# A change to a kernel

A Trainium2 kernel in raw Bass. Each change is traced through the code before it is run; then its result is given, and at the end why.

## The inputs

From the reference program:

~~~python
kernel_name = 'mk_xattn_ffn_d1_seqx_r2_b9f7f2'
~~~

The reference program's inputs, by name, type and shape:

~~~text
x: float32 [2, 2048, 512]
ctx_1024: float32 [2, 128, 512]
mask_Bx1xS2_bk0: bool [2, 1, 128]
L0_xattn_W_Q: float32 [512, 512]
L0_xattn_W_K: float32 [512, 512]
L0_xattn_W_V: float32 [512, 512]
L0_xattn_W_O: float32 [512, 512]
L0_ffn_weight: float32 [512, 512]
L0_ffn_bias: float32 [512]
~~~

## The kernel

This version passes the check below. Parts that the changes do not touch are left out, as marked.

~~~python
from contextlib import ExitStack
import numpy as np
import concourse.bass as bass
from concourse import mybir
F32 = mybir.dt.float32
F32R = mybir.dt.float32r
U8 = mybir.dt.uint8
U32 = mybir.dt.uint32
ALU = mybir.AluOpType
ACT = mybir.ActivationFunctionType
AX_X = mybir.AxisListType.X
P = 128
HEADS = 16
QBLOCK = 32
FP6_MAX = 7.5
EPS_LN = 1e-5
EPS_SCALE = 1e-30
EXP_MASK = 0x7F800000
MAGIC = 1.5 * 2.0 ** 20
TIE = 1.5 * 2.0 ** -22
MASKED = -30000.0
def attention_ffn(nc, x, ctx, mask, w_q, w_k, w_v, w_o, w_f, bias, out):
    B, S, D = x.shape
    NKEY = ctx.shape[1]
    assert NKEY == P and D == 512 and B == 2
    KC = D // P
    DH = D // HEADS
    HPC = P // DH
    TILES = 4
    TOK = TILES * P
    BLOCKS = B * S // TOK
    SCALE = 1.0 / float(np.sqrt(np.float32(DH)))
    VW = DH + 1
    NB = D // QBLOCK
    STACK = 3 * DH + 1
    Q_BANK = (1, 0, 0, 1)
    WO_BANK = (0, 1, 0, 1)
    FF_BANK = (0, 1, 0, 1)
# ... lines 39 to 41 left out
    with ExitStack() as es:
        def sb(name, shape, dt=F32):
            return es.enter_context(nc.sbuf_tensor(name, shape, dt))
        def sem(name):
            return es.enter_context(nc.semaphore(name))
        wq = [sb(f"wq_{s}", [P, KC, D], F32R) for s in ("hi", "lo")]
        wo = [sb(f"wo_{s}", [P, KC, D], F32R) for s in ("hi", "lo")]
        wf = [sb(f"wf_{s}", [P, KC, D], F32R) for s in ("hi", "lo")]
# ... lines 50 to 54 left out
        x_in = sb("x_in", [P, TILES, D])
        xn = sb("xn", [P, 2, D])
        xnT = [sb(f"xnT_{s}", [P, KC, TOK], F32R) for s in ("hi", "lo")]
        qT = [sb(f"qT_{s}", [P, KC, TOK], F32R) for s in ("hi", "lo")]
# ... lines 59 to 61 left out
        probs = sb("probs", [P, 2 * HPC, TOK])
        rsum = sb("rsum", [P, 2, 2 * HPC])
        attn = sb("attn", [P, TILES, D])
        attnT = [sb(f"attnT_{s}", [P, KC, P], F32R) for s in ("hi", "lo")]
        x_res = sb("x_res", [P, 2, D])
        x1 = sb("x1", [P, TILES, D])
        xq = sb("xq", [P, D])
        tq = sb("tq", [P, D])
        mg = sb("mg", [P, D])
        xd = sb("xd", [P, D])
        xdT = [sb(f"xdT_{s}", [P, KC, P], F32R) for s in ("hi", "lo")]
        stats = sb("stats", [P, 2, TILES, 6])
        mv = sb("mv", [P, 2, TILES, 2])
        veps = sb("veps", [P, 2, TILES])
        rstd = sb("rstd", [P, 2, TILES])
        mhalf = sb("mhalf", [P, TILES])
        amax = sb("amax", [P, NB])
        scl = sb("scl", [P, NB])
        rscl = sb("rscl", [P, NB])
        m_row = sb("m_row", [P, B, P], U8)
        m_col = sb("m_col", [P, B], U8)
        w_kv = probs
        w_stage = attn
        ctx_sb = xn
        ctxT = x1[:, B:2 * B, :]
        kT = attnT
        m_rowf = x1[:, 0, P:2 * P]
        v_rowf = x1[:, 0, 2 * P:3 * P]
        pick = x1[:, 0:B, 0:P]
# ... lines 91 to 94 left out
        bank = [es.enter_context(nc.psum_tensor(f"bank{i}", [P, 512], F32)) for i in range(8)]
        bank_tf = bank[0]
        bank_tb = bank[1]
        bank_g = bank[2:4]
        bank_s = bank[4:6]
        bank_m = bank[6:8]
        def banks4(b):
            return b[:].rearrange("p (k t) -> p k t", k=KC)
        mask_in = sem("mask_in")
# ... lines 104 to 115 left out
        ctxT_full = sem("ctxT_full")
# ... lines 117 to 127 left out
        x_full = sem("x_full")
        f_stat = sem("f_stat")
        f_var = sem("f_var")
        f_rstd = sem("f_rstd")
        xn_ready = sem("xn_ready")
        t1_full = sem("t1_full")
        xnT_hi = sem("xnT_hi")
        xnT_ready = sem("xnT_ready")
# ... lines 136 to 150 left out
        attnT_hi = sem("attnT_hi")
        attnT_ready = sem("attnT_ready")
        x_res_full = [sem(f"x_res_full{i}") for i in range(2)]
        wo_full = sem("wo_full")
        x1_ready = sem("x1_ready")
        b_stat = sem("b_stat")
        b_var = sem("b_var")
        b_rstd = sem("b_rstd")
        x1b_ready = sem("x1b_ready")
        xq_ready = sem("xq_ready")
        amax_ready = sem("amax_ready")
        scl_ready = sem("scl_ready")
        rscl_ready = sem("rscl_ready")
        tq_ready = sem("tq_ready")
# ... lines 165 to 168 left out
        xd_ready = sem("xd_ready")
# ... lines 170 to 174 left out
        stored = [sem(f"stored{i}") for i in range(TILES)]
        block = es.enter_context(nc.Block())
        ORDER = [
            "f load", "o t2 2", "o nrm 0", "b mx 3 0", "o wo 2", "o rnd 0", "o nrm 1", "o t2 3", "b mx 0 1",
            "o wo 3", "o t3 0", "o rnd 1", "o nrm 2", "b mx 1 1", "o ff 0", "b mx 2 1", "f ln", "o t3 1",
            "o rnd 2", "o nrm 3", "b mx 3 1", "o ff 1", "b mt", "f t1 0", "o t3 2", "o rnd 3", "f t1 1", "f t1 2",
            "f t1 3", "o ff 2", "f q 0", "b st 0", "o t3 3", "b st 1", "f q 1", "b st 2", "b pv 0", "b st 3",
            "o ff 3", "b st 4", "b pv 1", "b st 5", "f q 2", "b st 6", "b pv 2", "b st 7", "f q 3", "b pv 3",
            "f mx 0 0", "b t2 0", "f mx 1 0", "b wo 0", "b t2 1", "f mx 2 0", "b wo 1",
        ]
        def run(eng, stages, weights=None):
            def step(fb, bb, ob):
                for stage in ORDER:
                    side, what, *i = stage.split()
                    blk = {"f": fb, "b": bb, "o": ob}[side]
                    if blk is not None and what in stages:
                        stages[what](*blk, *map(int, i))
            step((0, 0, 0), None, None)
            if weights:
                weights()
            step((1, 0, 1), (0, 0, 0), None)
            with eng.Fori(0, BLOCKS // 2 - 1) as n:
                step((2 * n + 2, n + 1, 0), (2 * n + 1, n, 1), (2 * n, n, 0))
                step((2 * n + 3, n + 1, 1), (2 * n + 2, n + 1, 0), (2 * n + 1, n, 1))
            last = BLOCKS // 2 - 1
            step(None, (BLOCKS - 1, last, 1), (BLOCKS - 2, last, 0))
            step(None, None, (BLOCKS - 1, last, 1))
        def last_block(b):
            return isinstance(b, int) and b == BLOCKS - 1
        def wait_apart(eng, begun, *waits):
            waits = [(on, v if isinstance(v, int) else eng.to_reg(v)) for on, v in waits]
            eng.wait_ge(begun, 1)
            for on, v in waits:
                eng.wait_ge(on, v)
        @block.sync
        def _(sp):
            for b in range(B):
                sp.dma_start(m_col[:, b:b + 1], mask[b].rearrange("o k -> k o")).then_inc(mask_in, 16)
                sp.dma_start(m_row[:, b, :], mask[b].to_broadcast([P, P])).then_inc(mask_in, 16)
            for b in range(B):
                sp.dma_start(ctx_sb[:, b, :], ctx[b]).then_inc(ctx_in, 16)
            for i, w in enumerate((w_k, w_v)):
                sp.dma_start(w_kv[:, i * KC:(i + 1) * KC, :], w.rearrange("(k p) n -> p k n", p=P)).then_inc(wkv_in, 16)
            sp.dma_start(w_stage[:], w_q.rearrange("(k p) n -> p k n", p=P)).then_inc(wq_in, 16)
            sp.dma_start(bias_all[:], bias.rearrange("(o n) -> o n", o=1).to_broadcast([P, D])).then_inc(bias_in, 16)
            def load(b, n, bt):
                if isinstance(b, int) and b == 0:
                    sp.dma_start(x_in[:], x_blk[n, bt]).then_inc(x_full, 16)
                    for kb in range(B):
                        sp.wait_ge(k_lo, KC * (kb + 1))
                        for r, part in enumerate((0, 0, 1)):
                            for j in range(HPC):
                                sp.dma_start(k_stack[r * DH:(r + 1) * DH, kb, j:HEADS:HPC, :].bitcast(F32),
                                             kT[part][j * DH:(j + 1) * DH, :, :].bitcast(F32)).then_inc(k_stacked, 16)
                    return
                wait_apart(sp, x_full, (xn_ready, TILES * b))
                sp.dma_start(x_in[:], x_blk[n, bt]).then_inc(x_full, 16)
            def q(b, n, bt, c):
                if c % 2 == 0:
                    return
                st_done = HEADS * b - (HEADS // 2 if c == 1 else 0)
                wait_apart(sp, x_full, (qT_ready, KC * b + c + 1), *([] if isinstance(b, int) and b == 0 else
                                                                     [(st_full, st_done)]))
                for r, part in enumerate((0, 1, 0)):
                    for j in range(HPC):
                        sp.dma_start(q_stack[r * DH:(r + 1) * DH, (c - 1) * HPC + j:(c + 1) * HPC:HPC, :].bitcast(F32),
                                     qT[part][j * DH:(j + 1) * DH, c - 1:c + 1, :].bitcast(F32)).then_inc(
                                         q_stacked[c // 2], 16)
            def mt(b, n, bt):
                wait_apart(sp, x_full, (negmax_ready, b + 1))
                sp.dma_start(q_stack[3 * DH:STACK, :, :].bitcast(F32), neg_max[:, :].bitcast(F32)).then_inc(max_stacked, 16)
            def res(b, n, bt, i):
                wait_apart(sp, x_full, (x1_ready, TILES * b + i - 1 if i > 1 else TILES * b))
                sp.dma_start(x_res[:, i % 2, :], x_tile[n, bt, i]).then_inc(x_res_full[i % 2], 16)
            def pv(b, n, bt, g):
                if g < 2:
                    res(b, n, bt, g)
            def t2(b, n, bt, i):
                if i > 1:
                    res(b, n, bt, i)
            def ff(b, n, bt, i):
                wait_apart(sp, x_full, (o_ready, TILES * b + i + 1))
                sp.dma_start(out_tile[n, bt, i], x1[:, i, :]).then_inc(stored[i], 16)
            def weights():
                sp.wait_ge(w_lo, 1)
                sp.dma_start(w_stage[:], w_o.rearrange("(k p) n -> p k n", p=P)).then_inc(wo_in, 16)
                sp.wait_ge(w_lo, 2)
                sp.dma_start(w_stage[:], w_f.rearrange("(i p) n -> p i n", p=P)).then_inc(wf_in, 16)
            run(sp, {"load": load, "q": q, "mt": mt, "pv": pv, "t2": t2, "ff": ff}, weights)
            for i in range(TILES):
                sp.wait_ge(stored[i], 16 * BLOCKS)
        @block.gpsimd
        def _(pool):
            nc.gpsimd.memset(ident[:], 0.0).then_inc(const_raw, 1)
            nc.gpsimd.memset(upper[:], 1.0).then_inc(const_raw, 1)
            nc.gpsimd.memset(mhalf[:], -0.5).then_inc(const_raw, 1)
            pool.wait_ge(const_raw, 3)
            nc.gpsimd.memset(k_stack[3 * DH:STACK].bitcast(F32), 1.0).then_inc(const_raw, 1)
            pool.wait_ge(const_raw, 4)
            nc.gpsimd.memset(v_ones[:, :, :, DH:VW], 1.0).then_inc(const_raw, 1)
            pool.wait_ge(const_raw, 5)
            nc.gpsimd.affine_select(out=ident[:], in_=ident[:], compare_op=ALU.not_equal, fill=1.0, base=0,
                                    pattern=[[-1, P]], channel_multiplier=1).then_inc(const_ready, 1)
            nc.gpsimd.affine_select(out=upper[:], in_=upper[:], compare_op=ALU.is_gt, fill=0.0, base=0,
                                    pattern=[[1, P]], channel_multiplier=-1).then_inc(const_ready, 1)
            def per_block(t, v):
                return v[:].rearrange("p (n o) -> p n o", o=1).to_broadcast([P, NB, QBLOCK])
            def blocks(t):
                return t[:].rearrange("p (n e) -> p n e", e=QBLOCK)
            def over_scales(m):
                pool.wait_ge(rscl_ready, m + 1)
                pool.wait_ge(xd_ready, m)
                nc.gpsimd.tensor_tensor(blocks(tq), blocks(xq), per_block(tq, rscl), ALU.mult).then_inc(tq_ready, 1)
            def times_scales(m):
                pool.wait_ge(sum_ready, m + 1)
                nc.gpsimd.tensor_tensor(tq[:], tq[:], mg[:], ALU.subtract).then_inc(grid_ready, 1)
                pool.wait_ge(grid_ready, m + 1)
                pool.wait_ge(t3_full, m)
                nc.gpsimd.tensor_tensor(blocks(xd), blocks(tq), per_block(tq, scl), ALU.mult).then_inc(xd_ready, 1)
            def ln(b, n, bt):
                pool.wait_ge(f_var, b + 1)
                nc.gpsimd.tensor_tensor(rstd[:, 0, :], veps[:, 0, :], mhalf[:], ALU.pow).then_inc(f_rstd, 1)
            def wo_(b, n, bt, i):
                pool.wait_ge(b_var, TILES * b + i + 1)
                nc.gpsimd.tensor_tensor(rstd[:, 1, i:i + 1], veps[:, 1, i:i + 1], mhalf[:, 0:1],
                                        ALU.pow).then_inc(b_rstd, 1)
            def nrm(b, n, bt, i):
                over_scales(TILES * b + i + KC)
                nc.gpsimd.tensor_tensor(x1[:, i, :], x1[:, i, :], bias_all[:], ALU.add).then_inc(x1b_ready, 1)
            def rnd(b, n, bt, i):
                times_scales(TILES * b + i + KC)
            def weights():
                for i in range(KC):
                    over_scales(i)
                    times_scales(i)
                pool.wait_ge(bias_in, 16)
            run(pool, {"ln": ln, "wo": wo_, "nrm": nrm, "rnd": rnd}, weights)
        @block.scalar
        def _(act):
            def copy(dst, src, ready, scale=1.0):
                nc.scalar.activation(dst, src, ACT.Copy, scale=scale).then_inc(ready, 1)
            for b in range(B):
                for c in range(KC):
                    act.wait_ge(k_full, KC * b + c + 1)
                    if b and c == 0:
                        act.wait_ge(k_stacked, 16 * 3 * HPC)
                    copy(kT[0][:, c, :], bank_g[c % 2][:, 0:P], k_hi)
            act.wait_ge(wq_in, 16)
            copy(wq[0][:], w_stage[:], w_hi)
            def t1(b, n, bt, i):
                act.wait_ge(q_full, KC * b)
                act.wait_ge(t1_full, TILES * b + i + 1)
                copy(xnT[0][:, :, i * P:(i + 1) * P], banks4(bank_tf), xnT_hi)
            def q(b, n, bt, c):
                act.wait_ge(q_stacked[c // 2], 16 * 3 * HPC * b)
                act.wait_ge(q_full, KC * b + c + 1)
                copy(qT[0][:, c, :], bank_g[Q_BANK[c]][:], qT_hi)
            def mt(b, n, bt):
                act.wait_ge(max_stacked, 16 * b)
                act.wait_ge(mt_full, b + 1)
                copy(neg_max[:, :], bank_tf[0:HEADS, :], negmax_ready, scale=-1.0)
            def st(b, n, bt, pair):
                g = 2 * pair // HPC
                act.wait_ge(pv_full, 2 * (KC * b + g - 1) if g > 1 else 2 * KC * b)
                for h in range(2 * pair, 2 * pair + 2):
                    act.wait_ge(st_full, HEADS * b + h + 1)
                    nc.scalar.activation(probs[:, h % (2 * HPC), :], bank_s[h % 2][:], ACT.Exp,
                                         bias=mask_bias[:, bt:bt + 1], scale=SCALE).then_inc(probs_ready, 1)
            def t2(b, n, bt, i):
                act.wait_ge(wo_full, TILES * b + i)
                act.wait_ge(t2_full, TILES * b + i + 1)
                copy(attnT[0][:], banks4(bank_tf), attnT_hi)
            def t3(b, n, bt, i):
                act.wait_ge(ff_full, TILES * b + i)
                act.wait_ge(t3_full, TILES * b + i + 1 + KC)
                copy(xdT[0][:], banks4(bank_tb), xdT_hi)
            def weights():
                act.wait_ge(wo_in, 16)
                copy(wo[0][:], w_stage[:], w_hi)
                for i in range(KC):
                    act.wait_ge(t3_full, i + 1)
                    copy(wf[0][:, :, i * P:(i + 1) * P], banks4(bank_tb), xdT_hi)
            run(act, {"t1": t1, "q": q, "mt": mt, "st": st, "t2": t2, "t3": t3}, weights)
        @block.vector
        def _(dve):
            def lo(dst, src, hi_part, ready):
                nc.vector.tensor_tensor(dst, src, hi_part.bitcast(F32), ALU.subtract).then_inc(ready, 1)
            step_count = [0]
            def mask_chain(ins):
                step_count[0] += 1
                ins.then_inc(mask_step, 1)
                dve.wait_ge(mask_step, step_count[0])
            dve.wait_ge(mask_in, 16 * 2 * B)
            mask_chain(nc.vector.tensor_copy(m_colf[:], m_col[:]))
            mask_chain(nc.vector.tensor_scalar(mask_bias[:], m_colf[:], MASKED, None, ALU.mult))
            nc.vector.tensor_scalar(v_colf[:], m_colf[:], -1.0, 1.0, ALU.mult, ALU.add).then_inc(valid_ready, 1)
            dve.wait_ge(before_full, 1)
            mask_chain(nc.vector.tensor_scalar(first[:], bank_g[0][:, 0:B], 0.0, None, ALU.is_equal))
# ... lines 373 to 380 left out
            for b in range(B):
                dve.wait_ge(ctxT_full, b + 1)
                nc.vector.tensor_copy(ctxT[:, b, :], bank_m[b][:]).then_inc(ctxT_ready, 1)
            for b in range(B):
# ... lines 385 to 389 left out
                                      bank_s[b][:].rearrange("p (h d) -> p h d", d=DH)).then_inc(v_ready, 1)
            dve.wait_ge(w_hi, 1)
            lo(wq[1][:], w_stage[:], wq[0][:], w_lo)
            def scales(m):
                nc.vector.tensor_reduce(amax[:], xq[:].rearrange("p (n e) -> p n e", e=QBLOCK), AX_X, ALU.max,
                                        apply_absolute_value=True).then_inc(amax_ready, 1)
                dve.wait_ge(amax_ready, m + 1)
                dve.wait_ge(xd_ready, m)
                nc.vector.tensor_scalar(scl[:], amax[:], 1.0 / FP6_MAX, EPS_SCALE, ALU.mult,
                                        ALU.max).then_inc(scl_ready, 1)
                dve.wait_ge(scl_ready, m + 1)
                nc.vector.reciprocal(rscl[:], scl[:]).then_inc(rscl_ready, 1)
            def round_to_grid(m):
                dve.wait_ge(tq_ready, m + 1)
                nc.vector.tensor_scalar(mg[:].bitcast(U32), tq[:].bitcast(U32), EXP_MASK, None,
                                        ALU.bitwise_and).then_inc(exp_ready, 1)
                dve.wait_ge(exp_ready, m + 1)
                nc.vector.tensor_scalar(mg[:], mg[:], 1.0, MAGIC, ALU.max, ALU.mult).then_inc(mg_ready, 1)
                dve.wait_ge(mg_ready, m + 1)
                nc.vector.scalar_tensor_tensor(tq[:], tq[:], -TIE, mg[:], ALU.add, ALU.add).then_inc(sum_ready, 1)
            def normalise(b, i):
                dve.wait_ge(t1_full, TILES * b + i - 1 if i > 1 else TILES * b)
                nc.vector.tensor_scalar(xn[:, i % 2, :], x_in[:, i, :], mv[:, 0, i, 0:1], rstd[:, 0, i:i + 1],
                                        ALU.subtract, ALU.mult).then_inc(xn_ready, 1)
            def ln(b, n, bt):
                if isinstance(b, int) and b == 0:
                    dve.wait_ge(ctxT_full, B)
                dve.wait_ge(x_full, 16 * (b + 1))
                for i in range(TILES):
                    nc.vector.bn_stats(stats[:, 0, i, :], x_in[:, i, :]).then_inc(f_stat, 1)
                wait_apart(dve, x_full, (f_stat, 2 * TILES * b + TILES))
                for i in range(TILES):
                    nc.vector.bn_aggr(mv[:, 0, i, :], stats[:, 0, i, :]).then_inc(f_stat, 1)
                dve.wait_ge(f_stat, 2 * TILES * (b + 1))
                nc.vector.tensor_scalar(veps[:, 0, :], mv[:, 0, :, 1], EPS_LN, None, ALU.add).then_inc(f_var, 1)
                dve.wait_ge(f_rstd, b + 1)
                normalise(b, 0)
                normalise(b, 1)
            def t1(b, n, bt, i):
                dve.wait_ge(xnT_hi, TILES * b + i + 1)
                lo(xnT[1][:, :, i * P:(i + 1) * P], banks4(bank_tf), xnT[0][:, :, i * P:(i + 1) * P], xnT_ready)
                if i + 2 < TILES:
                    normalise(b, i + 2)
            def q(b, n, bt, c):
                dve.wait_ge(qT_hi, KC * b + c + 1)
                lo(qT[1][:, c, :], bank_g[Q_BANK[c]][:], qT[0][:, c, :], qT_ready)
            def mx(b, n, bt, i, half):
                for g in range(2 * half, 2 * half + 2):
                    dve.wait_ge(mx_full, 2 * (2 * TILES * b + TILES * half + i) + g % 2 + 1)
                    nc.vector.tensor_reduce(row_max[:, i, g * HPC:(g + 1) * HPC],
                                            bank_s[g % 2][:].rearrange("p (h k) -> p h k", k=P), AX_X,
                                            ALU.max).then_inc(mx_ready, 1)
            def pv(b, n, bt, g):
                if g == 0:
                    dve.wait_ge(t2_full, TILES * b)
                for pair in range(2):
                    u = 2 * (KC * b + g) + pair
                    dve.wait_ge(pv_full, u + 1)
                    got = bank_m[pair][:, 0:2 * HPC * VW].rearrange("p (h w) -> p h w", w=VW)
                    nc.vector.reciprocal(rsum[:, pair, :], got[:, :, DH]).then_inc(rsum_ready, 1)
                    dve.wait_ge(rsum_ready, u + 1)
                    nc.vector.tensor_tensor(
                        attn[:, 2 * pair:2 * pair + 2, g * P:(g + 1) * P].rearrange("p i (h d) -> p i h d", d=DH),
                        got[:, :, 0:DH].rearrange("p (i h) d -> p i h d", i=2),
                        rsum[:, pair, :].rearrange("p (i h o) -> p i h o", i=2, o=1).to_broadcast([P, 2, HPC, DH]),
                        ALU.mult).then_inc(attn_ready, 1)
            def t2(b, n, bt, i):
                dve.wait_ge(attnT_hi, TILES * b + i + 1)
                lo(attnT[1][:], banks4(bank_tf), attnT[0][:], attnT_ready)
            def wo_(b, n, bt, i):
                t = TILES * b + i
                dve.wait_ge(x_res_full[i % 2], 16 * (2 * b + i // 2 + 1))
                dve.wait_ge(stored[i], 16 * b)
                dve.wait_ge(wo_full, t + 1)
                nc.vector.tensor_tensor(x1[:, i, :], bank_g[WO_BANK[i]][:], x_res[:, i % 2, :], ALU.add).then_inc(x1_ready, 1)
                dve.wait_ge(x1_ready, t + 1)
                nc.vector.bn_stats(stats[:, 1, i, :], x1[:, i, :]).then_inc(b_stat, 1)
                wait_apart(dve, x_full, (b_stat, 2 * t + 1))
                nc.vector.bn_aggr(mv[:, 1, i, :], stats[:, 1, i, :]).then_inc(b_stat, 1)
                dve.wait_ge(b_stat, 2 * t + 2)
                nc.vector.tensor_scalar(veps[:, 1, i:i + 1], mv[:, 1, i, 1:2], EPS_LN, None, ALU.add).then_inc(b_var, 1)
            def nrm(b, n, bt, i):
                t = TILES * b + i
                dve.wait_ge(b_rstd, t + 1)
                dve.wait_ge(tq_ready, t + KC)
                nc.vector.tensor_scalar(xq[:], x1[:, i, :], mv[:, 1, i, 0:1], rstd[:, 1, i:i + 1], ALU.subtract,
                                        ALU.mult).then_inc(xq_ready, 1)
                dve.wait_ge(xq_ready, t + 1)
                scales(t + KC)
            def rnd(b, n, bt, i):
                round_to_grid(TILES * b + i + KC)
            def t3(b, n, bt, i):
                dve.wait_ge(xdT_hi, TILES * b + i + KC + 1)
                lo(xdT[1][:], banks4(bank_tb), xdT[0][:], xdT_ready)
            def ff(b, n, bt, i):
                t = TILES * b + i
                dve.wait_ge(x1b_ready, t + 1)
                dve.wait_ge(ff_full, t + 1)
                nc.vector.tensor_tensor(x1[:, i, :], bank_g[FF_BANK[i]][:], x1[:, i, :],
                                        ALU.add).then_inc(o_ready, 1)
            def weights():
                dve.wait_ge(w_hi, 2)
                lo(wo[1][:], w_stage[:], wo[0][:], w_lo)
                dve.wait_ge(wf_in, 16)
                for i in range(KC):
                    dve.wait_ge(tq_ready, i)
                    nc.vector.tensor_copy(xq[:], w_stage[:, i, :]).then_inc(wf_row, 1)
                    dve.wait_ge(wf_row, i + 1)
                    scales(i)
                    round_to_grid(i)
                    dve.wait_ge(xdT_hi, i + 1)
                    lo(wf[1][:, :, i * P:(i + 1) * P], banks4(bank_tb), wf[0][:, :, i * P:(i + 1) * P], xdT_ready)
            run(dve, {"ln": ln, "t1": t1, "q": q, "mx": mx, "pv": pv, "t2": t2, "wo": wo_, "nrm": nrm, "rnd": rnd,
                      "t3": t3, "ff": ff}, weights)
        @block.tensor
        def _(pe):
            def transpose4(dst, src):
                for k in range(KC):
                    last = nc.tensor.transpose(dst[:, k * P:(k + 1) * P], src[:, k * P:(k + 1) * P], ident[:])
                return last
            def product(dst, lhs, rhs):
                terms = [(k, a, c) for k in range(KC) for a, c in ((0, 0), (0, 1), (1, 0))]
                for n, (k, a, c) in enumerate(terms):
                    last = nc.tensor.matmul(dst, lhs(a, k), rhs(c, k), start=n == 0, stop=n == len(terms) - 1)
                return last
            pe.wait_ge(const_ready, 2)
            pe.wait_ge(valid_ready, 1)
            nc.tensor.matmul(bank_g[0][:, 0:B], upper[:], v_colf[:], start=True, stop=True).then_inc(before_full, 1)
            pe.wait_ge(ctx_in, 16 * B)
            for b in range(B):
                pe.wait_ge(pick_ready, b + 1)
                for k in range(KC):
                    last = nc.tensor.matmul(bank_m[b][:, k * P:(k + 1) * P], ctx_sb[:, b, k * P:(k + 1) * P],
                                            pick[:, b, :], start=True, stop=True)
                last.then_inc(ctxT_full, 1)
            pe.wait_ge(wkv_in, 16 * 2)
            for b in range(B):
# ... lines 527 to 538 left out
            def t1(b, n, bt, i):
                pe.wait_ge(xn_ready, TILES * b + i + 1)
                if i == 0:
                    pe.wait_ge(negmax_ready, b)
                else:
                    pe.wait_ge(xnT_ready, TILES * b + i)
                transpose4(bank_tf, xn[:, i % 2, :]).then_inc(t1_full, 1)
            def q(b, n, bt, c):
                if c == 0:
                    pe.wait_ge(xnT_ready, TILES * (b + 1))
                    if isinstance(b, int) and b == 0:
                        pe.wait_ge(w_lo, 1)
                        pe.wait_ge(k_lo, KC * B)
                if c == 2:
                    pe.wait_ge(qT_ready, KC * b + 2)
                elif not isinstance(b, int):
                    pe.wait_ge(o_ready, TILES * b + (2, 3, 0, 4)[c] - 2 * TILES)
                elif c == 3:
                    pe.wait_ge(qT_ready, KC * b + 1)
                product(bank_g[Q_BANK[c]][:], lambda a, k: wq[a][:, k, c * P:(c + 1) * P],
                        lambda a, k: xnT[a][:, k, :]).then_inc(q_full, 1)
            def mx(b, n, bt, i, half):
                if i == 0:
                    pe.wait_ge(q_stacked[half], 16 * 3 * HPC * (b + 1))
                    if half == 0 and isinstance(b, int) and b < B:
                        pe.wait_ge(k_stacked, 16 * 3 * HPC * B)
                for g in range(2 * half, 2 * half + 2):
                    if i == 0 and g < 2:
                        if isinstance(b, int) and b == 0:
                            pe.wait_ge(v_ready, B)
                        else:
                            pe.wait_ge(probs_ready, HEADS * b)
                    else:
                        pe.wait_ge(mx_ready, 2 * (2 * TILES * b + TILES * half + i) + g % 2 - 1)
                    for j in range(HPC):
                        h = g * HPC + j
                        last = nc.tensor.matmul(bank_s[g % 2][:, j * P:(j + 1) * P],
                                                q_stack[0:3 * DH, h, i * P:(i + 1) * P],
                                                k_stack[0:3 * DH, bt, h, :], start=True, stop=True)
                    last.then_inc(mx_full, 1)
            def mt(b, n, bt):
                pe.wait_ge(mx_ready, KC * TILES * (b + 1))
                pe.wait_ge(attnT_ready, TILES * b)
                for i in range(TILES):
                    last = nc.tensor.transpose(bank_tf[0:HEADS, i * P:(i + 1) * P], row_max[:, i, :], ident[:])
                last.then_inc(mt_full, 1)
            def st(b, n, bt, pair):
                if pair == 0:
                    pe.wait_ge(max_stacked, 16 * (b + 1))
                for h in range(2 * pair, 2 * pair + 2):
                    pe.wait_ge(probs_ready, HEADS * b + h - 1 if h > 1 else HEADS * b)
                    nc.tensor.matmul(bank_s[h % 2][:], k_stack[0:STACK, bt, h, :], q_stack[0:STACK, h, :],
                                     start=True, stop=True).then_inc(st_full, 1)
            def pv(b, n, bt, g):
                pe.wait_ge(probs_ready, HEADS * b + (g + 1) * HPC)
                for pair in range(2):
                    if not (isinstance(b, int) and b == 0 and g == 0):
                        pe.wait_ge(attn_ready, 2 * (KC * b + g) + pair - 1)
                    for i in range(2):
                        for j in range(HPC):
                            h, at = g * HPC + j, (i * HPC + j) * VW
                            last = nc.tensor.matmul(bank_m[pair][:, at:at + VW],
                                                    probs[:, h % (2 * HPC), (2 * pair + i) * P:(2 * pair + i + 1) * P],
                                                    v_ones[:, bt, h, :], start=True, stop=True)
                    last.then_inc(pv_full, 1)
            def t2(b, n, bt, i):
                if i == 0:
                    pe.wait_ge(attn_ready, 2 * KC * (b + 1))
                    if not last_block(b):
                        pe.wait_ge(xnT_ready, TILES * (b + 2))
                else:
                    pe.wait_ge(attnT_ready, TILES * b + i)
                transpose4(bank_tf, attn[:, i, :]).then_inc(t2_full, 1)
            def wo_(b, n, bt, i):
                pe.wait_ge(attnT_ready, TILES * b + i + 1)
                if i > 1:
                    pe.wait_ge(x1_ready, TILES * b + i - 1)
                elif last_block(b):
                    pe.wait_ge(o_ready, TILES * b)
                else:
                    pe.wait_ge(qT_ready, KC * (b + 1) + i + 3)
                product(bank_g[WO_BANK[i]][:], lambda a, k: attnT[a][:, k, :], lambda a, k: wo[a][:, k, :]).then_inc(
                    wo_full, 1)
            def t3(b, n, bt, i):
                pe.wait_ge(xd_ready, KC + TILES * b + i + 1)
                pe.wait_ge(xdT_ready, KC + TILES * b + i)
                transpose4(bank_tb, xd).then_inc(t3_full, 1)
            def ff(b, n, bt, i):
                pe.wait_ge(xdT_ready, KC + TILES * b + i + 1)
                if i < 2:
                    pe.wait_ge(x1_ready, TILES * b + i + 3)
                elif i == 2:
                    pe.wait_ge(o_ready, TILES * b + 1)
                elif isinstance(b, int) and b > BLOCKS - 3:
                    pe.wait_ge(o_ready, TILES * b + 2)
                else:
                    pe.wait_ge(qT_ready, KC * (b + 2) + 1)
                product(bank_g[FF_BANK[i]][:], lambda a, k: xdT[a][:, k, :], lambda a, k: wf[a][:, k, :]).then_inc(
                    ff_full, 1)
            def weights():
                for i in range(KC):
                    pe.wait_ge(xd_ready, i + 1)
                    pe.wait_ge(xdT_ready, i)
                    transpose4(bank_tb, xd).then_inc(t3_full, 1)
                pe.wait_ge(v_ready, B)
            run(pe, {"t1": t1, "q": q, "mx": mx, "mt": mt, "st": st, "pv": pv, "t2": t2, "wo": wo_, "t3": t3,
                     "ff": ff}, weights)
_INS = ["x", "ctx_1024", "mask_Bx1xS2_bk0", "L0_xattn_W_Q", "L0_xattn_W_K", "L0_xattn_W_V", "L0_xattn_W_O",
        "L0_ffn_weight", "L0_ffn_bias"]
def kernel(**inputs):
# ... lines 649 to 652 left out
    for name in _INS:
        a = np.ascontiguousarray(inputs[name])
        arrays[f"in_{name}"] = a
        args.append(nc.dram_tensor(f"in_{name}", a.shape, mybir.dt.from_np(a.dtype), kind="ExternalInput").ap())
    out = nc.dram_tensor("out_x", args[0].shape, F32, kind="ExternalOutput").ap()
# ... lines 658 to 661 left out
~~~

## The check

Each version is built for the chip and then run in the instruction-level simulator with its race detector on. The run must end, and the outputs must be finite and agree with the reference within bounds. A version can fail by a data race, a semaphore race, a deadlock, NaN or inf, wrong values, a read of memory that it has not written, or a refusal by the build. The simulator fills memory that was never written with NaN and refuses most reads of bytes that still belong to an earlier tile.

## Change 1, to the kernel above

~~~diff
--- before.py
+++ after.py
@@ -62,7 +62,7 @@
         probs = sb("probs", [P, 2 * HPC, TOK])
         rsum = sb("rsum", [P, 2, 2 * HPC])
         attn = sb("attn", [P, TILES, D])
-        attnT = [sb(f"attnT_{s}", [P, KC, P], F32R) for s in ("hi", "lo")]
+        attnT = [sb(f"attnT_{s}", [P, 2, KC, P], F32R) for s in ("hi", "lo")]
         x_res = sb("x_res", [P, 2, D])
         x1 = sb("x1", [P, TILES, D])
         xq = sb("xq", [P, D])
@@ -73,18 +73,20 @@
         stats = sb("stats", [P, 2, TILES, 6])
         mv = sb("mv", [P, 2, TILES, 2])
         veps = sb("veps", [P, 2, TILES])
+        nmean = sb("nmean", [P, 2, TILES])
         rstd = sb("rstd", [P, 2, TILES])
+        shift = sb("shift", [P, 2, TILES])
         mhalf = sb("mhalf", [P, TILES])
         amax = sb("amax", [P, NB])
-        scl = sb("scl", [P, NB])
-        rscl = sb("rscl", [P, NB])
+        scl = sb("scl", [P, 2, NB])
+        rscl = sb("rscl", [P, 2, NB])
         m_row = sb("m_row", [P, B, P], U8)
         m_col = sb("m_col", [P, B], U8)
         w_kv = probs
         w_stage = attn
         ctx_sb = xn
         ctxT = x1[:, B:2 * B, :]
-        kT = attnT
+        kT = [t[:, 0] for t in attnT]
         m_rowf = x1[:, 0, P:2 * P]
         v_rowf = x1[:, 0, 2 * P:3 * P]
         pick = x1[:, 0:B, 0:P]
@@ -129,6 +131,7 @@
         f_stat = sem("f_stat")
         f_var = sem("f_var")
         f_rstd = sem("f_rstd")
+        f_shift = sem("f_shift")
         xn_ready = sem("xn_ready")
         t1_full = sem("t1_full")
         xnT_hi = sem("xnT_hi")
@@ -156,6 +159,7 @@
         b_stat = sem("b_stat")
         b_var = sem("b_var")
         b_rstd = sem("b_rstd")
+        b_shift = sem("b_shift")
         x1b_ready = sem("x1b_ready")
         xq_ready = sem("xq_ready")
         amax_ready = sem("amax_ready")
@@ -175,12 +179,17 @@
         stored = [sem(f"stored{i}") for i in range(TILES)]
         block = es.enter_context(nc.Block())
         ORDER = [
-            "f load", "o t2 2", "o nrm 0", "b mx 3 0", "o wo 2", "o rnd 0", "o nrm 1", "o t2 3", "b mx 0 1",
-            "o wo 3", "o t3 0", "o rnd 1", "o nrm 2", "b mx 1 1", "o ff 0", "b mx 2 1", "f ln", "o t3 1",
-            "o rnd 2", "o nrm 3", "b mx 3 1", "o ff 1", "b mt", "f t1 0", "o t3 2", "o rnd 3", "f t1 1", "f t1 2",
-            "f t1 3", "o ff 2", "f q 0", "b st 0", "o t3 3", "b st 1", "f q 1", "b st 2", "b pv 0", "b st 3",
-            "o ff 3", "b st 4", "b pv 1", "b st 5", "f q 2", "b st 6", "b pv 2", "b st 7", "f q 3", "b pv 3",
-            "f mx 0 0", "b t2 0", "f mx 1 0", "b wo 0", "b t2 1", "f mx 2 0", "b wo 1",
+            "o t2 2", "f load", "b mr 2 0", "o x1 0", "o t2l 2", "b mx 3 0", "o sc 0", "o wo 2", "b mr 3 0",
+            "o t2 3", "o x1 1", "o t2l 3", "o rnd 0", "b mx 0 1", "o sc 1", "o wo 3", "b mr 0 1", "o bi 0",
+            "o x1 2", "o t3 0", "o t3l 0", "o rnd 1", "b mx 1 1", "o bi 1", "o ff 0", "o sc 2", "o x1 3", "b mr 1 1",
+            "b mx 2 1", "o t3 1", "o t3l 1", "o rnd 2", "f ln", "o ff 1", "o sc 3", "o bi 2", "b mr 2 1",
+            "b mx 3 1", "o out 0", "f xn 0", "f xn 1", "b mr 3 1", "b mt", "o t3 2", "o rnd 3",
+            "o t3l 2", "f t1 0", "f t1l 0", "f xn 2", "f t1 1", "f t1l 1", "o out 1", "f xn 3", "o bi 3", "f t1 2", "f t1l 2",
+            "o ff 2", "f t1 3", "f t1l 3", "f q 0", "b st 0", "f ql 0", "o t3 3", "o t3l 3", "b st 1", "o out 2",
+            "f q 1", "f ql 1", "b st 2", "b pv 0", "b av 0", "b st 3", "o ff 3", "b st 4", "b pv 1", "o out 3",
+            "b av 1", "b st 5", "f q 2", "f ql 2", "b st 6", "b pv 2", "b av 2", "b st 7", "f q 3", "b pv 3",
+            "f ql 3", "b av 3", "f mx 0 0", "b t2 0", "b t2l 0", "f mr 0 0", "f mx 1 0", "b t2 1", "b wo 0",
+            "b t2l 1", "f mr 1 0", "f mx 2 0", "b wo 1",
         ]
         def run(eng, stages, weights=None):
             def step(fb, bb, ob):
@@ -252,7 +261,7 @@
             def t2(b, n, bt, i):
                 if i > 1:
                     res(b, n, bt, i)
-            def ff(b, n, bt, i):
+            def store(b, n, bt, i):
                 wait_apart(sp, x_full, (o_ready, TILES * b + i + 1))
                 sp.dma_start(out_tile[n, bt, i], x1[:, i, :]).then_inc(stored[i], 16)
             def weights():
@@ -260,7 +269,7 @@
                 sp.dma_start(w_stage[:], w_o.rearrange("(k p) n -> p k n", p=P)).then_inc(wo_in, 16)
                 sp.wait_ge(w_lo, 2)
                 sp.dma_start(w_stage[:], w_f.rearrange("(i p) n -> p i n", p=P)).then_inc(wf_in, 16)
-            run(sp, {"load": load, "q": q, "mt": mt, "pv": pv, "t2": t2, "ff": ff}, weights)
+            run(sp, {"load": load, "q": q, "mt": mt, "pv": pv, "t2": t2, "out": store}, weights)
             for i in range(TILES):
                 sp.wait_ge(stored[i], 16 * BLOCKS)
         @block.gpsimd
@@ -277,38 +286,46 @@
                                     pattern=[[-1, P]], channel_multiplier=1).then_inc(const_ready, 1)
             nc.gpsimd.affine_select(out=upper[:], in_=upper[:], compare_op=ALU.is_gt, fill=0.0, base=0,
                                     pattern=[[1, P]], channel_multiplier=-1).then_inc(const_ready, 1)
-            def per_block(t, v):
-                return v[:].rearrange("p (n o) -> p n o", o=1).to_broadcast([P, NB, QBLOCK])
+            def per_block(v):
+                return v.rearrange("p (n o) -> p n o", o=1).to_broadcast([P, NB, QBLOCK])
             def blocks(t):
                 return t[:].rearrange("p (n e) -> p n e", e=QBLOCK)
-            def over_scales(m):
+            def over_scales(m, m0):
                 pool.wait_ge(rscl_ready, m + 1)
                 pool.wait_ge(xd_ready, m)
-                nc.gpsimd.tensor_tensor(blocks(tq), blocks(xq), per_block(tq, rscl), ALU.mult).then_inc(tq_ready, 1)
-            def times_scales(m):
+                nc.gpsimd.tensor_tensor(blocks(tq), blocks(xq), per_block(rscl[:, m0 % 2, :]), ALU.mult).then_inc(
+                    tq_ready, 1)
+            def times_scales(m, m0):
                 pool.wait_ge(sum_ready, m + 1)
                 nc.gpsimd.tensor_tensor(tq[:], tq[:], mg[:], ALU.subtract).then_inc(grid_ready, 1)
                 pool.wait_ge(grid_ready, m + 1)
                 pool.wait_ge(t3_full, m)
-                nc.gpsimd.tensor_tensor(blocks(xd), blocks(tq), per_block(tq, scl), ALU.mult).then_inc(xd_ready, 1)
+                nc.gpsimd.tensor_tensor(blocks(xd), blocks(tq), per_block(scl[:, m0 % 2, :]), ALU.mult).then_inc(
+                    xd_ready, 1)
             def ln(b, n, bt):
-                pool.wait_ge(f_var, b + 1)
+                pool.wait_ge(f_var, 2 * (b + 1))
                 nc.gpsimd.tensor_tensor(rstd[:, 0, :], veps[:, 0, :], mhalf[:], ALU.pow).then_inc(f_rstd, 1)
-            def wo_(b, n, bt, i):
-                pool.wait_ge(b_var, TILES * b + i + 1)
-                nc.gpsimd.tensor_tensor(rstd[:, 1, i:i + 1], veps[:, 1, i:i + 1], mhalf[:, 0:1],
-                                        ALU.pow).then_inc(b_rstd, 1)
-            def nrm(b, n, bt, i):
-                over_scales(TILES * b + i + KC)
+                pool.wait_ge(f_rstd, b + 1)
+                nc.gpsimd.tensor_tensor(shift[:, 0, :], nmean[:, 0, :], rstd[:, 0, :], ALU.mult).then_inc(f_shift, 1)
+            def x1_(b, n, bt, i):
+                at = (slice(None), 1, slice(i, i + 1))
+                pool.wait_ge(b_var, 2 * (TILES * b + i + 1))
+                nc.gpsimd.tensor_tensor(rstd[at], veps[at], mhalf[:, 0:1], ALU.pow).then_inc(b_rstd, 1)
+                pool.wait_ge(b_rstd, TILES * b + i + 1)
+                nc.gpsimd.tensor_tensor(shift[at], nmean[at], rstd[at], ALU.mult).then_inc(b_shift, 1)
+            def sc(b, n, bt, i):
+                over_scales(TILES * b + i + KC, i)
+            def rnd(b, n, bt, i):
+                times_scales(TILES * b + i + KC, i)
+            def bi(b, n, bt, i):
+                pool.wait_ge(xq_ready, TILES * b + i + 1)
                 nc.gpsimd.tensor_tensor(x1[:, i, :], x1[:, i, :], bias_all[:], ALU.add).then_inc(x1b_ready, 1)
-            def rnd(b, n, bt, i):
-                times_scales(TILES * b + i + KC)
             def weights():
                 for i in range(KC):
-                    over_scales(i)
-                    times_scales(i)
+                    over_scales(i, i)
+                    times_scales(i, i)
                 pool.wait_ge(bias_in, 16)
-            run(pool, {"ln": ln, "wo": wo_, "nrm": nrm, "rnd": rnd}, weights)
+            run(pool, {"ln": ln, "x1": x1_, "sc": sc, "rnd": rnd, "bi": bi}, weights)
         @block.scalar
         def _(act):
             def copy(dst, src, ready, scale=1.0):
@@ -321,6 +338,19 @@
                     copy(kT[0][:, c, :], bank_g[c % 2][:, 0:P], k_hi)
             act.wait_ge(wq_in, 16)
             copy(wq[0][:], w_stage[:], w_hi)
+            def normalise(dst, src, half, i, ready):
+                nc.scalar.activation(dst, src, ACT.Identity, bias=shift[:, half, i:i + 1],
+                                     scale=rstd[:, half, i:i + 1]).then_inc(ready, 1)
+            def xn_(b, n, bt, i):
+                if isinstance(b, int) and b == 0 and i == 0:
+                    act.wait_ge(ctxT_full, B)
+                act.wait_ge(t1_full, TILES * b + i - 1 if i > 1 else TILES * b)
+                act.wait_ge(f_shift, b + 1)
+                normalise(xn[:, i % 2, :], x_in[:, i, :], 0, i, xn_ready)
+            def sc(b, n, bt, i):
+                act.wait_ge(tq_ready, TILES * b + i + KC)
+                act.wait_ge(b_shift, TILES * b + i + 1)
+                normalise(xq[:], x1[:, i, :], 1, i, xq_ready)
             def t1(b, n, bt, i):
                 act.wait_ge(q_full, KC * b)
                 act.wait_ge(t1_full, TILES * b + i + 1)
@@ -341,9 +371,9 @@
                     nc.scalar.activation(probs[:, h % (2 * HPC), :], bank_s[h % 2][:], ACT.Exp,
                                          bias=mask_bias[:, bt:bt + 1], scale=SCALE).then_inc(probs_ready, 1)
             def t2(b, n, bt, i):
-                act.wait_ge(wo_full, TILES * b + i)
+                act.wait_ge(wo_full, TILES * b + i - 1 if i > 1 else TILES * b)
                 act.wait_ge(t2_full, TILES * b + i + 1)
-                copy(attnT[0][:], banks4(bank_tf), attnT_hi)
+                copy(attnT[0][:, i % 2], banks4(bank_tf), attnT_hi)
             def t3(b, n, bt, i):
                 act.wait_ge(ff_full, TILES * b + i)
                 act.wait_ge(t3_full, TILES * b + i + 1 + KC)
@@ -354,7 +384,7 @@
                 for i in range(KC):
                     act.wait_ge(t3_full, i + 1)
                     copy(wf[0][:, :, i * P:(i + 1) * P], banks4(bank_tb), xdT_hi)
-            run(act, {"t1": t1, "q": q, "mt": mt, "st": st, "t2": t2, "t3": t3}, weights)
+            run(act, {"xn": xn_, "t1": t1, "q": q, "mt": mt, "st": st, "t2": t2, "sc": sc, "t3": t3}, weights)
         @block.vector
         def _(dve):
             def lo(dst, src, hi_part, ready):
@@ -390,15 +420,16 @@
                                       bank_s[b][:].rearrange("p (h d) -> p h d", d=DH)).then_inc(v_ready, 1)
             dve.wait_ge(w_hi, 1)
             lo(wq[1][:], w_stage[:], wq[0][:], w_lo)
-            def scales(m):
+            def scales(m, m0):
                 nc.vector.tensor_reduce(amax[:], xq[:].rearrange("p (n e) -> p n e", e=QBLOCK), AX_X, ALU.max,
                                         apply_absolute_value=True).then_inc(amax_ready, 1)
                 dve.wait_ge(amax_ready, m + 1)
-                dve.wait_ge(xd_ready, m)
-                nc.vector.tensor_scalar(scl[:], amax[:], 1.0 / FP6_MAX, EPS_SCALE, ALU.mult,
+                if not (isinstance(m, int) and m < 2):
+                    dve.wait_ge(xd_ready, m - 1)
+                nc.vector.tensor_scalar(scl[:, m0 % 2, :], amax[:], 1.0 / FP6_MAX, EPS_SCALE, ALU.mult,
                                         ALU.max).then_inc(scl_ready, 1)
                 dve.wait_ge(scl_ready, m + 1)
-                nc.vector.reciprocal(rscl[:], scl[:]).then_inc(rscl_ready, 1)
+                nc.vector.reciprocal(rscl[:, m0 % 2, :], scl[:, m0 % 2, :]).then_inc(rscl_ready, 1)
             def round_to_grid(m):
                 dve.wait_ge(tq_ready, m + 1)
                 nc.vector.tensor_scalar(mg[:].bitcast(U32), tq[:].bitcast(U32), EXP_MASK, None,
@@ -407,39 +438,29 @@
                 nc.vector.tensor_scalar(mg[:], mg[:], 1.0, MAGIC, ALU.max, ALU.mult).then_inc(mg_ready, 1)
                 dve.wait_ge(mg_ready, m + 1)
                 nc.vector.scalar_tensor_tensor(tq[:], tq[:], -TIE, mg[:], ALU.add, ALU.add).then_inc(sum_ready, 1)
-            def normalise(b, i):
-                dve.wait_ge(t1_full, TILES * b + i - 1 if i > 1 else TILES * b)
-                nc.vector.tensor_scalar(xn[:, i % 2, :], x_in[:, i, :], mv[:, 0, i, 0:1], rstd[:, 0, i:i + 1],
-                                        ALU.subtract, ALU.mult).then_inc(xn_ready, 1)
             def ln(b, n, bt):
-                if isinstance(b, int) and b == 0:
-                    dve.wait_ge(ctxT_full, B)
                 dve.wait_ge(x_full, 16 * (b + 1))
                 for i in range(TILES):
                     nc.vector.bn_stats(stats[:, 0, i, :], x_in[:, i, :]).then_inc(f_stat, 1)
-                wait_apart(dve, x_full, (f_stat, 2 * TILES * b + TILES))
+                wait_apart(dve, x_full, (xn_ready, TILES * b), (f_stat, 2 * TILES * b + TILES))
                 for i in range(TILES):
                     nc.vector.bn_aggr(mv[:, 0, i, :], stats[:, 0, i, :]).then_inc(f_stat, 1)
                 dve.wait_ge(f_stat, 2 * TILES * (b + 1))
                 nc.vector.tensor_scalar(veps[:, 0, :], mv[:, 0, :, 1], EPS_LN, None, ALU.add).then_inc(f_var, 1)
-                dve.wait_ge(f_rstd, b + 1)
-                normalise(b, 0)
-                normalise(b, 1)
-            def t1(b, n, bt, i):
+                nc.vector.tensor_scalar(nmean[:, 0, :], mv[:, 0, :, 0], -1.0, None, ALU.mult).then_inc(f_var, 1)
+            def t1l(b, n, bt, i):
                 dve.wait_ge(xnT_hi, TILES * b + i + 1)
                 lo(xnT[1][:, :, i * P:(i + 1) * P], banks4(bank_tf), xnT[0][:, :, i * P:(i + 1) * P], xnT_ready)
-                if i + 2 < TILES:
-                    normalise(b, i + 2)
-            def q(b, n, bt, c):
+            def ql(b, n, bt, c):
                 dve.wait_ge(qT_hi, KC * b + c + 1)
                 lo(qT[1][:, c, :], bank_g[Q_BANK[c]][:], qT[0][:, c, :], qT_ready)
-            def mx(b, n, bt, i, half):
+            def mr(b, n, bt, i, half):
                 for g in range(2 * half, 2 * half + 2):
                     dve.wait_ge(mx_full, 2 * (2 * TILES * b + TILES * half + i) + g % 2 + 1)
                     nc.vector.tensor_reduce(row_max[:, i, g * HPC:(g + 1) * HPC],
                                             bank_s[g % 2][:].rearrange("p (h k) -> p h k", k=P), AX_X,
                                             ALU.max).then_inc(mx_ready, 1)
-            def pv(b, n, bt, g):
+            def av(b, n, bt, g):
                 if g == 0:
                     dve.wait_ge(t2_full, TILES * b)
                 for pair in range(2):
@@ -453,10 +474,10 @@
                         got[:, :, 0:DH].rearrange("p (i h) d -> p i h d", i=2),
                         rsum[:, pair, :].rearrange("p (i h o) -> p i h o", i=2, o=1).to_broadcast([P, 2, HPC, DH]),
                         ALU.mult).then_inc(attn_ready, 1)
-            def t2(b, n, bt, i):
+            def t2l(b, n, bt, i):
                 dve.wait_ge(attnT_hi, TILES * b + i + 1)
-                lo(attnT[1][:], banks4(bank_tf), attnT[0][:], attnT_ready)
-            def wo_(b, n, bt, i):
+                lo(attnT[1][:, i % 2], banks4(bank_tf), attnT[0][:, i % 2], attnT_ready)
+            def x1_(b, n, bt, i):
                 t = TILES * b + i
                 dve.wait_ge(x_res_full[i % 2], 16 * (2 * b + i // 2 + 1))
                 dve.wait_ge(stored[i], 16 * b)
@@ -468,20 +489,16 @@
                 nc.vector.bn_aggr(mv[:, 1, i, :], stats[:, 1, i, :]).then_inc(b_stat, 1)
                 dve.wait_ge(b_stat, 2 * t + 2)
                 nc.vector.tensor_scalar(veps[:, 1, i:i + 1], mv[:, 1, i, 1:2], EPS_LN, None, ALU.add).then_inc(b_var, 1)
-            def nrm(b, n, bt, i):
-                t = TILES * b + i
-                dve.wait_ge(b_rstd, t + 1)
-                dve.wait_ge(tq_ready, t + KC)
-                nc.vector.tensor_scalar(xq[:], x1[:, i, :], mv[:, 1, i, 0:1], rstd[:, 1, i:i + 1], ALU.subtract,
-                                        ALU.mult).then_inc(xq_ready, 1)
-                dve.wait_ge(xq_ready, t + 1)
-                scales(t + KC)
+                nc.vector.tensor_scalar(nmean[:, 1, i:i + 1], mv[:, 1, i, 0:1], -1.0, None, ALU.mult).then_inc(b_var, 1)
+            def sc(b, n, bt, i):
+                dve.wait_ge(xq_ready, TILES * b + i + 1)
+                scales(TILES * b + i + KC, i)
             def rnd(b, n, bt, i):
                 round_to_grid(TILES * b + i + KC)
-            def t3(b, n, bt, i):
+            def t3l(b, n, bt, i):
                 dve.wait_ge(xdT_hi, TILES * b + i + KC + 1)
                 lo(xdT[1][:], banks4(bank_tb), xdT[0][:], xdT_ready)
-            def ff(b, n, bt, i):
+            def out_(b, n, bt, i):
                 t = TILES * b + i
                 dve.wait_ge(x1b_ready, t + 1)
                 dve.wait_ge(ff_full, t + 1)
@@ -495,12 +512,12 @@
                     dve.wait_ge(tq_ready, i)
                     nc.vector.tensor_copy(xq[:], w_stage[:, i, :]).then_inc(wf_row, 1)
                     dve.wait_ge(wf_row, i + 1)
-                    scales(i)
+                    scales(i, i)
                     round_to_grid(i)
                     dve.wait_ge(xdT_hi, i + 1)
                     lo(wf[1][:, :, i * P:(i + 1) * P], banks4(bank_tb), wf[0][:, :, i * P:(i + 1) * P], xdT_ready)
-            run(dve, {"ln": ln, "t1": t1, "q": q, "mx": mx, "pv": pv, "t2": t2, "wo": wo_, "nrm": nrm, "rnd": rnd,
-                      "t3": t3, "ff": ff}, weights)
+            run(dve, {"ln": ln, "t1l": t1l, "ql": ql, "mr": mr, "av": av, "t2l": t2l, "x1": x1_, "sc": sc,
+                      "rnd": rnd, "t3l": t3l, "out": out_}, weights)
         @block.tensor
         def _(pe):
             def transpose4(dst, src):
@@ -617,7 +634,7 @@
                     pe.wait_ge(o_ready, TILES * b)
                 else:
                     pe.wait_ge(qT_ready, KC * (b + 1) + i + 3)
-                product(bank_g[WO_BANK[i]][:], lambda a, k: attnT[a][:, k, :], lambda a, k: wo[a][:, k, :]).then_inc(
+                product(bank_g[WO_BANK[i]][:], lambda a, k: attnT[a][:, i % 2, k, :], lambda a, k: wo[a][:, k, :]).then_inc(
                     wo_full, 1)
             def t3(b, n, bt, i):
                 pe.wait_ge(xd_ready, KC + TILES * b + i + 1)
~~~

### Trace

1. Hunks in order.
- `attnT` gains a slot axis `[P, 2, KC, P]`; `nmean` and `shift` are new; `scl` and `rscl` gain two slots; `kT` becomes slot 0 of `attnT`.
- Semaphores `f_shift` and `b_shift` are new.
- `ORDER` is rewritten. Vector stages get their own names (`t1l`, `ql`, `mr`, `av`, `t2l`, `x1`, `sc`, `t3l`, `out`), Scalar gains `xn` and `sc`, Pool gains `x1`, `sc` and `bi`.
- SP stores at `out`.
- Pool computes `rstd` and then `shift`; `f_var` and `b_var` count two per unit; the bias add moves to `bi`.
- Scalar normalises with Identity; its `t2` waits on a relaxed `wo_full`.
- Vector loses `normalise` and its `ctxT_full` wait; `scales` waits `xd_ready, m - 1`.
- PE reads `attnT[a][:, i % 2, k, :]`.

2. Does it fit? Printed buffers before the change: weights 49152, x_in 8192, xn 4096, xnT 16384, qT 16384, probs 16384, attn 8192, attnT 4096, x_res 4096, x1 8192, four row buffers 8192, xdT 4096, small ones about 850; together about 148306. Declarations of `k_stack`, `q_stack`, `v_ones`, `neg_max`, `row_max`, `bias_all`, `ident` and `upper` are left out. Their uses imply about 16384 + 32768 + 4224 + 2048 + 256 + 2048 + 1024 = 58752, giving about 207058. Growth is 4096 + 32 + 32 + 128 (with `scl`, `rscl` at 64 more each), so about 211300. The Trainium skill's SBUF page gives about 208 KiB usable, 212992. It fits by roughly 1.6 KiB, with the hidden declarations as the caveat.

3. Operands. `nc.scalar.activation(... ACT.Identity, bias=shift[...], scale=rstd[...])` has two `[P,1]` SBUF pointers; the ScalarE page allows both. Pool works only on SBUF. `t[:, 0]` is an access pattern that is indexed again, as `ctxT` already is. Legal.

4. Values: x·rstd + (−mean·rstd) equals (x−mean)·rstd up to rounding. The sign comes from `mv[:, 0, :, 0], -1.0`. A few grid ties may flip, each a small difference.

5. Front normalisation, b=0: Vector increments `f_var` to 2; Pool waits 2, writes rstd, waits `f_rstd` 1, writes shift; Scalar waits `f_shift` 1. At b=1, can Vector overwrite `nmean`, `veps` or `mv` early? `wait_apart(dve, x_full, (xn_ready, TILES * b), ...)` requires 4 finished normalisations, which imply shift was computed. The same wait, through `f_var`, protects `rstd` and `shift` against Scalar's reads. `x_in` is reloaded after `xn_ready` 4b; the bn_stats reads precede that through `f_var`.

6. The removed `ctxT_full` wait guarded `xn`, alias of `ctx_sb`. The writer is now Scalar, and `act.wait_ge(ctxT_full, B)` stands before its first write. Slot reuse: xn 2 waits `t1_full` 4b+1, xn 3 waits 4b+2.

7. Back half, tile t: `b_var` 2(t+1), `b_rstd` t+1, `b_shift` t+1, then Scalar writes xq. Is xq still read? `tq_ready` t+4 says Pool finished with the earlier row, and Pool had waited `rscl_ready`, so Vector's reduce is done too. The bias add writes `x1` in place, while Scalar reads it: `pool.wait_ge(xq_ready, TILES * b + i + 1)` orders it. The next block's write of `x1`, `mv`, `veps` and `nmean` at i waits `stored[i]` 16b, which implies out, bi, xq and shift.

8. `scl` slots: m=0 and m=1 use fresh slots. m=2 waits `xd_ready` 1, which is times_scales(0), the last reader of slot 0. For m=4+4b+i the slot is i%2, equal to m%2. `rscl`'s reader precedes that same xd. `tq` and `mg` keep the `xd_ready, m` wait in `over_scales`. No race.

9. `attnT` slots: Scalar t2 at i=0 and 1 waits `wo_full` 4b (all of the earlier block), i=2 waits 4b+1 (wo 0 finished with slot 0), i=3 waits 4b+2. The lo half follows `attnT_hi`. First use after `kT`: PE's mx waits every `k_stacked`, upstream of all attention data. `bank_tf` is rewritten only after `attnT_ready` 4b+i.

10. Does the new order cycle? Producers against consumers along ORDER:
- mx 3 0 needs mr 2 0; mx 0 1 needs mr 3 0; mx 1 1, 2 1, 3 1 need mr 0 1, 1 1, 2 1; each is earlier. mt follows mr 3 1. mx 1 0 and 2 0 follow mr 0 0 and 1 0. "f mx 2 0" is drained by "b mr 2 0" next step.
- wo 2 needs x1 0 and t2l 2; wo 3 needs x1 1 and t2l 3: earlier.
- Pool runs x1 0, sc 0, x1 1, rnd 0, sc 1, bi 0, x1 2, rnd 1, bi 1, sc 2, x1 3, rnd 2, ln, sc 3, bi 2, rnd 3, bi 3. Every sc follows the preceding rnd; rnd 1, 2, 3 follow t3 0, 1, 2.
- Scalar t3 1, 2, 3 follow ff 0, 1, 2. ff 0 needs x1 2 and t3l 0; ff 1 needs x1 3 and t3l 1; all earlier.

11. SP's `t2 2` now precedes the load and waits `x1_ready` 4b+1, although "o x1 0" comes later. Does x1 0 need SP's load? It needs x_res from pv 0, an earlier store, and wo 0; none is behind SP here. SP t2 3 waits x1 1 in the same harmless way; its chain runs through mx 3 0, sc 0 and Pool x1 1. No cycle.

12. `bank_g` on PE runs wo2(0), wo3(1), ff0(0), ff1(1), ff2(0), q0(1), q1(0), ff3(1), q2(0), q3(1), wo0(0), wo1(1). Waits: x1_ready +1, +2, +3, +4; o_ready +1; for q0 and q1 o_ready +2 and +3; ff3 on qT_ready +1; q2 on qT_ready +2; q3 on o_ready +4; wo0 and wo1 on qT_ready +3 and +4. Each names the last reader of its bank. out 1 precedes q 0, out 2 precedes q 1, and ql 0 precedes ff 3.

13. Ends: block 1 is static, and q0 reuses bank 1 after mx of block 0 waited `q_stacked`, hence all qT. The last block's wo waits o_ready 4b, after out 3; ff 3 of the last two blocks waits out 1. mr has all eight pairs, out all four. `row_max` is rewritten after mx_full increments that follow mt; the TensorE page says matmuls complete in program order.

14. Forecast: no fault was found. The riskiest new access is Pool's in-place bias add on `x1` beside Scalar's read, closed by `pool.wait_ge(xq_ready, TILES * b + i + 1)`. The remaining doubts are the thin space margin and rounding at grid ties. A pass is expected.

Verdict before the run: it passes the check (chance of passing: 85 in 100).

### Result

The version passed the check.

## Why change 1 passed

A near version deadlocked:

~~~text
DeadlockException: Deadlock detected!
simulate(): machine quiescent with 22 timeline(s) still parked — deadlock:
  core 0 I-126: parked on SemWait { wait: SyncWait { sync_type: semaphore, id: 142, ant_name: Some("negmax_ready"), wait_mode: sem_ge_imm, wait_value: Some(1), wait_reg: None }, receive_overhead_ns: 0 }
  core 0 I-1643: parked on SemWait { wait: SyncWait { sync_type: semaphore, id: 132, ant_name: Some("xnT_hi"), wait_mode: sem_ge_imm, wait_value: Some(5), wait_reg: None }, receive_overhead_ns: 7 }
[cut]
~~~

From that version to this one:

~~~diff
--- before.py
+++ after.py
@@ -184,6 +184,6 @@
             "o x1 2", "o t3 0", "o t3l 0", "o rnd 1", "b mx 1 1", "o bi 1", "o ff 0", "o sc 2", "o x1 3", "b mr 1 1",
             "b mx 2 1", "o t3 1", "o t3l 1", "o rnd 2", "f ln", "o ff 1", "o sc 3", "o bi 2", "b mr 2 1",
-            "b mx 3 1", "o out 0", "f xn 0", "f xn 1", "b mr 3 1", "f t1 0", "o t3 2", "f t1l 0", "o rnd 3",
-            "b mt", "o t3l 2", "f xn 2", "f t1 1", "f t1l 1", "o out 1", "f xn 3", "o bi 3", "f t1 2", "f t1l 2",
+            "b mx 3 1", "o out 0", "f xn 0", "f xn 1", "b mr 3 1", "b mt", "o t3 2", "o rnd 3",
+            "o t3l 2", "f t1 0", "f t1l 0", "f xn 2", "f t1 1", "f t1l 1", "o out 1", "f xn 3", "o bi 3", "f t1 2", "f t1l 2",
             "o ff 2", "f t1 3", "f t1l 3", "f q 0", "b st 0", "f ql 0", "o t3 3", "o t3l 3", "b st 1", "o out 2",
             "f q 1", "f ql 1", "b st 2", "b pv 0", "b av 0", "b st 3", "o ff 3", "b st 4", "b pv 1", "o out 3",
~~~

The riskiest place is the order of `b mt` and `f t1 0` in `ORDER`. Both write `bank_tf`. PE runs its stages in list order, and `t1` at i = 0 does `pe.wait_ge(negmax_ready, b)`. In the second prologue step f is block 1 and b is block 0, so it waits for 1. That increment comes from Scalar's `mt`, which waits `mt_full` 1 from PE's own `mt` of block 0. This version lists `"b mr 3 1", "b mt", "o t3 2"` before `"f t1 0"`, so the increment can arrive.

The near version lists `"f t1 0"` before `"b mt"`: PE waits for a signal that its own later stage must start. The message fits. The `xnT_hi` wait for 5 is Vector's `t1l`, 4·1 + 0 + 1, whose transpose never ran. The `negmax_ready` wait for 1 fits both PE's `t1` and SP's `mt`, and the message names no engine. Its number I-126 is far below Vector's I-1643, and the code writes SP's instructions first and PE's last, so the printed line is likely SP's; both wait for the same missing increment.

The deciding rule comes from the code: a stage must not precede, on its engine, the stage whose result its wait needs. Vector's eight `mr` stages of block 0, with two `mx_ready` increments each, all precede `b mt`, so PE's `mt` wait for 16 is met too.

On a chip. No chip run of this version is shown, and a pass in the simulator leaves that open.

The trace in hindsight. Step 10 decided the forecast through its cycle check, but it stopped at "mt follows mr 3 1" and never tested `negmax_ready` between `mt` and `t1 0`, the edge the near version broke.

Step 9 is false in "`bank_tf` is rewritten only after `attnT_ready` 4b+i": `t1` at i = 0 waits `negmax_ready` b, later `t1` waits `xnT_ready` 4b+i, and `t2` at i = 0 waits `xnT_ready` 4(b+2) except in the last block.

Step 11 names the wrong Pool stage: Vector's `x1` 1 is reached through `sc` 0, whose `xq` needs the `b_shift` of Pool's `x1` 0. Pool's `x1` 1 itself waits for `b_var` from Vector's `x1` 1. The conclusion of no cycle there still holds.

Step 2 rests on left-out declarations; its sum recounts to 211346 of about 212,800 bytes. The pass settles the doubts about space and grid ties for this check only.

To carry over. When a hand-written stage order is rearranged, trace for each stage on an in-order engine whether its wait depends, even through another engine, on a later stage of the same engine, and include the waits that hand over a shared PSUM bank.
